# Shortening the layer-0 survey pipeline by one tile: new stage lags, a moved PSUM tile and reordered work on four engines

A Trainium2 kernel in raw Bass, reviewed for correctness before it was run.

## The reference

~~~python
import numpy as np
import jax
import jax.numpy as jnp
def _softmax(x, axis=-1):
    return jax.nn.softmax(x, axis=axis)
def _gelu(x):
    return jax.nn.gelu(x, approximate=True)
def _silu(x):
    return jax.nn.silu(x)
def _sigmoid(x):
    return jax.nn.sigmoid(x)
def _layernorm(x, axis=-1, eps=1e-05):
    m = jnp.mean(x, axis=axis, keepdims=True)
    v = jnp.var(x, axis=axis, keepdims=True)
    return (x - m) / jnp.sqrt(v + eps)
def _scatter_add(tgt, idx, src, axis=0):
    return tgt.at[idx].add(src)
def _segment_sum(src, seg, n):
    return jax.ops.segment_sum(src, seg, n)
kernel_name = 'mk_adj_preln_d2_adj_r2_6a01e2'
def setup_inputs(seed: int=0):
    np.random.seed(seed)
    _w = jnp.asarray
    def _rec_inputs():
        import jax
        import jax.numpy as jnp
        _gk = jax.random.key(seed)
        x = -0.0005207 + 1.001 * jax.random.normal(jax.random.fold_in(_gk, 1), (8192, 128), jnp.float32)
        _a = jax.random.bernoulli(jax.random.fold_in(_gk, 2), 0.000488281, (8192, 8192))
        _a = jnp.logical_or(_a, jnp.swapaxes(_a, -1, -2))
        _a = jnp.logical_or(_a, jnp.eye(8192, dtype=bool))
        adj = _a.astype(jnp.int32)
        return (x, adj)
    x, adj = _rec_inputs()
    def _L0_gnn_setup():
        import jax, jax.numpy as jnp
        import numpy as np
        ALPHA = 0.2
        NEG_INF = -9000000000000000.0
        key = jax.random.key(seed)
        k1, k2, k3, k4 = jax.random.split(key, 4)
        N, F_in, F_out = (4096, 128, 128)
        x = jax.random.normal(k1, (N, F_in), dtype=jnp.float32)
        adj = jax.random.randint(k2, (N, N), 0, 2, dtype=jnp.int32)
        W = jax.random.normal(k3, (F_in, F_out), dtype=jnp.float32) * (1.0 / np.sqrt(F_in))
        a = jax.random.normal(k4, (2 * F_out, 1), dtype=jnp.float32) * 0.05
        return {'x': x, 'adj': adj, 'W': W, 'a': a}
    _L0_gnn_all = _L0_gnn_setup()
    _L0_gnn_in = {k: v for k, v in _L0_gnn_all.items() if k in ('W', 'a')}
    del _L0_gnn_all
    def _L1_gnn_setup():
        import math
        import jax, jax.numpy as jnp
        import numpy as np
        N = 4096
        F_IN = 128
        F_OUT = 128
        key = jax.random.key(seed)
        ks = jax.random.split(key, 9)
        s = 1.0 / math.sqrt(F_IN)
        return {'x': jax.random.normal(ks[0], (N, F_IN), dtype=jnp.float32), 'adj': jax.random.randint(ks[1], (N, N), 0, 2, dtype=jnp.int32), 'Wq': jax.random.uniform(ks[2], (F_OUT, F_IN), jnp.float32, -s, s), 'bq': jax.random.uniform(ks[3], (F_OUT,), jnp.float32, -s, s), 'Wk': jax.random.uniform(ks[4], (F_OUT, F_IN), jnp.float32, -s, s), 'bk': jax.random.uniform(ks[5], (F_OUT,), jnp.float32, -s, s), 'Wv': jax.random.uniform(ks[6], (F_OUT, F_IN), jnp.float32, -s, s), 'bv': jax.random.uniform(ks[7], (F_OUT,), jnp.float32, -s, s)}
    _L1_gnn_all = _L1_gnn_setup()
    _L1_gnn_in = {k: v for k, v in _L1_gnn_all.items() if k in ('Wq', 'bq', 'Wk', 'bk', 'Wv', 'bv')}
    del _L1_gnn_all
    return {'x': x, 'adj': adj, 'L0_gnn_W': _L0_gnn_in['W'], 'L0_gnn_a': _L0_gnn_in['a'], 'L1_gnn_Wq': _L1_gnn_in['Wq'], 'L1_gnn_bq': _L1_gnn_in['bq'], 'L1_gnn_Wk': _L1_gnn_in['Wk'], 'L1_gnn_bk': _L1_gnn_in['bk'], 'L1_gnn_Wv': _L1_gnn_in['Wv'], 'L1_gnn_bv': _L1_gnn_in['bv']}
def reference(x, adj, L0_gnn_W, L0_gnn_a, L1_gnn_Wq, L1_gnn_bq, L1_gnn_Wk, L1_gnn_bk, L1_gnn_Wv, L1_gnn_bv):
    import jax
    import jax.numpy as jnp
    def _L0_gnn_ref(x, adj, W, a):
        import jax, jax.numpy as jnp
        import numpy as np
        ALPHA = 0.2
        NEG_INF = -9000000000000000.0
        h = x @ W
        F_out = h.shape[1]
        a1 = a[:F_out, 0]
        a2 = a[F_out:, 0]
        s1 = h @ a1
        s2 = h @ a2
        e = jax.nn.leaky_relu(s1[:, None] + s2[None, :], negative_slope=ALPHA)
        scores = jnp.where(adj > 0, e, NEG_INF)
        attention = jax.nn.softmax(scores, axis=1)
        h_prime = attention @ h
        return jax.nn.elu(h_prime)
    def _L1_gnn_ref(x, adj, Wq, bq, Wk, bk, Wv, bv):
        import math
        import jax, jax.numpy as jnp
        import numpy as np
        N = 4096
        F_IN = 128
        F_OUT = 128
        q = x @ Wq.T + bq
        k = x @ Wk.T + bk
        v = x @ Wv.T + bv
        d = q.shape[-1]
        scores = q @ k.T / jnp.sqrt(jnp.asarray(d, q.dtype))
        neg = jnp.asarray(-9000000000000000.0, scores.dtype)
        scores = jnp.where(adj > 0, scores, neg)
        attention = jax.nn.softmax(scores, axis=-1)
        att = attention @ v
        return jax.nn.elu(att)
    h = jnp.maximum(_layernorm(x, axis=-1), 0.0)
    x = x + _L0_gnn_ref(h, adj, L0_gnn_W, L0_gnn_a)
    h = jnp.maximum(_layernorm(x, axis=-1), 0.0)
    x = x + _L1_gnn_ref(h, adj, L1_gnn_Wq, L1_gnn_bq, L1_gnn_Wk, L1_gnn_bk, L1_gnn_Wv, L1_gnn_bv)
    return x
_drawn_inputs = setup_inputs
def setup_inputs(seed=0):
    import zlib
    import numpy as np
    out = dict(_drawn_inputs(seed))
    spreads = {}
    factors = {'L1_gnn_Wq': 4.857, 'L1_gnn_bq': 8.0, 'L1_gnn_Wk': 4.468, 'L1_gnn_bk': 8.0}
    for name, (base, spread) in spreads.items():
        noise = np.random.default_rng([zlib.crc32(name.encode()), seed]).standard_normal(out[name].shape)
        drawn = base * np.exp(spread * noise) if base else spread * noise
        out[name] = jnp.asarray(drawn.astype(out[name].dtype))
    for name, factor in factors.items():
        out[name] = (out[name] * factor).astype(out[name].dtype)
    return out
~~~

## The kernel before

This version passed the check below.

Parts that the change does not touch are left out, as marked.

~~~python
from contextlib import ExitStack
import concourse.bass as bass
from concourse import mybir
P = 128
F32 = mybir.dt.float32
F16 = mybir.dt.float16
BF16 = mybir.dt.bfloat16
I32 = mybir.dt.int32
U32 = mybir.dt.uint32
U16 = mybir.dt.uint16
ALU = mybir.AluOpType
ACT = mybir.ActivationFunctionType
AX = mybir.AxisListType
NEG = -9000000000000000.0
ALPHA = 0.2
EPS = 1e-05
SEGS = 16
PLACE = 64
PARTS = 8
WORDS = 8 * PARTS
DEPTH = 3
ROUND = 1.5 * 2 ** 29
SLOTS = 24
REGULAR = 6
OVER = SLOTS - REGULAR
OWN = 1 + REGULAR
CHUNKS = 3
ROWS = OWN + CHUNKS
QCOLS = CHUNKS * 128
GROUP = 4
QUARTERS = 4
WIDTH = 132
LISTED = 129
DEALT = 155
def two_layer_graph_attention(nc, x, adj, W, a, Wq, bq, Wk, bk, Wv, bv, out):
    N, D = x.shape
    assert D == P and N == SEGS * 512
    T = N // P
    G = T // GROUP
    SCALE = float(D) ** -0.5
    DE = D + 1
    QUARTER = N // QUARTERS
    x_tiles = x.rearrange("(t p) d -> p t d", p=P)
    out_tiles = out.rearrange("(t p) d -> p t d", p=P)
    col = lambda v: v.rearrange("(p o) -> p o", o=1)
    table0 = nc.dram_tensor("table0", [N + 1, WIDTH], F32, kind="Internal").ap()
    table1 = nc.dram_tensor("table1", [N + 1, D], F32, kind="Internal").ap()
    with ExitStack() as ctx:
        ARENA = 53000
        arena = ctx.enter_context(nc.sbuf_tensor("arena", [P, ARENA], F32))
        psum = ctx.enter_context(nc.psum_tensor("psum", [P, 8, 512], F32))
        sem = lambda name: ctx.enter_context(nc.semaphore(name))
        top = [0]
        def place(shape, dt=F32):
            count = 1
            for n in shape:
                count *= n
            words = -(-count * (2 if dt in (BF16, F16, U16) else 4) // 4)
            words += words % 2
            v = arena[:, top[0]:top[0] + words]
# ... lines 61 to 70 left out
        X = place([T, D])
# ... lines 72 to 109 left out
        S = place([2, 1 + SLOTS])
# ... lines 111 to 198 left out
        wpmax = place([QUARTERS])
        wnmax = place([1])
        wrsum = place([1])
        wrrec = place([1])
        wAT = place([P])
        wz = place([D])
        wzneg = place([D])
        wzexp = place([D])
        wzpos = place([D])
        bank = lambda n: psum[:, n, :]
        V = [bank(0), bank(1)]
        deal_ps = [bank(2 + k)[:, 0:CHUNKS * DEALT].rearrange("p (c k) -> p c k", c=CHUNKS) for k in range(2)]
        acc_ps = [bank(4), bank(5)]
        by_slot_ps = [bank(6)[:, 32 * k:32 * k + OVER] for k in range(2)]
        max_ps = [bank(6)[:, 64 + 8 * k:64 + 8 * k + CHUNKS] for k in range(2)]
        ends_ps = bank(7)[:, 0:2]
        bad_ps = bank(7)[0:1, 104:105]
        own_ps = [bank(k)[:, 0:CHUNKS * P].rearrange("p (c q) -> p c q", c=CHUNKS) for k in range(2)]
        uq_ps = [bank(2 + k)[:, 0:CHUNKS * DE].rearrange("p (c d) -> p c d", c=CHUNKS) for k in range(2)]
        h_col_ps = bank(7)[:, 0:P]
        u_ps = bank(7)[:, 128:128 + DE]
        accT_ps = [bank(4 + k)[:, 256:256 + P] for k in range(2)]
        o_ps = [bank(4 + k)[:, 384:384 + D] for k in range(2)]
        consts_in = sem("consts_in")
        x_in = [sem(f"x_in{k}") for k in range(4)]
        diag_in = sem("diag_in")
        pool_consts = sem("pool_consts")
        dve_consts = sem("dve_consts")
        spread_done = sem("spread_done")
        w_turned = sem("w_turned")
        w_turned_sb = sem("w_turned_sb")
# ... lines 230 to 335 left out
        w_at_done = sem("w_at_done")
        w_o_done = sem("w_o_done")
        w_z_done = sem("w_z_done")
        w_zneg_done = sem("w_zneg_done")
        w_zpos_done = sem("w_zpos_done")
        w_zexp_done = sem("w_zexp_done")
        w_y_done = sem("w_y_done")
        w_x_done = sem("w_x_done")
        WCH = 512
        WCHUNKS = N // WCH
        PER_QUARTER = max(QUARTER // WCH, 1)
        WTILES = WCH // P
        wpsS = [bank(0), bank(1)]
        wpsT = [bank(2), bank(3)]
        block = ctx.enter_context(nc.Block())
        PICK, LATE, DONE = 3, 6, 7
        PAIRS = T // 2
        UNITS = T // 2
        def live(t, lag):
            return not isinstance(t, int) or 0 <= t - lag < T
        def at_least(eng, what, n):
            if not isinstance(n, int) or n > 0:
                eng.wait_ge(what, n)
        def unrolled(body, end):
            for g in range(end):
                body(g)
        def bodies(eng, body, lo, hi, end):
            for g in range(lo):
                body(g)
            with eng.Fori(lo, hi) as g:
                body(g)
            for g in range(hi, end):
                body(g)
        def counted(eng, n, body):
            body(0, True)
            with eng.Fori(1, n) as i:
                body(i, False)
        def groups(eng, body):
            body(0, True, G == 1)
            with eng.Fori(1, G - 1) as g:
                body(g, False, False)
            body(G - 1, False, True)
        one = lambda v: v.rearrange("p (o k) -> p o k", o=1)
        @block.sync
        def _(sp):
# ... lines 381 to 393 left out
            def load_self(v, k):
                sp.dma_start(Gt[:, k, 0, :], table0[bass.ds(v * P + 1, P), :]).then_inc(self_in[k], 16)
            def load_group(g):
                for b in range(GROUP):
                    s = g * GROUP + b
                    if live(s, -2):
                        for q in range(QUARTERS):
                            sp.wait_ge(mask_done, QUARTERS * s + q + 1)
                            load_adj(s + 2, b % 2, q)
                    if isinstance(s, int) and s == 5:
                        sp.wait_ge(zeros_in, 32)
                        for k in range(4):
                            sp.wait_ge(table0_in[k], 16 * UNITS // 4)
                        load_self(0, 0)
                    if not isinstance(s, int) or 5 <= s < T + 4:
                        at_least(sp, summed, s - 7)
                        load_self(s - 4, b)
                    if b == 2 and (not isinstance(g, int) or 0 <= g - 3 < G):
                        sp.wait_ge(stage_done, (g - 2) * GROUP)
                        sp.dma_start(table1[1:N + 1, :].rearrange("(t p) d -> p t d", p=P)
                                     [:, bass.ds((g - 3) * GROUP, GROUP), :], stage[:, :, :]).then_inc(table1_in, 16)
            bodies(sp, load_group, 4, 15, 19)
            sp.wait_ge(flag_done, 1)
            whole = sp.value_load(flag[0:1, 0:1], min_val=0, max_val=1)
            with sp.If(whole > 0):
                sp.wait_ge(x_done, T)
                sp.wait_ge(stage_done, T)
                sp.wait_ge(table1_in, 16 * G)
                sp.dma_start(X[:, :, :], x_tiles).then_inc(w_x_again, 16)
                for layer in range(2):
                    def load_whole(t, first):
                        for q in range(QUARTERS):
                            if layer or not first:
                                sp.wait_ge(w_adj_used[q], t + layer * T)
                            elif q == 0:
                                sp.wait_ge(w_x_again, 16)
                            sp.dma_start(wadj[:, q, :], adj[bass.ds(t * P, P), q * QUARTER:(q + 1) * QUARTER])\
                              .then_inc(w_adj_in[q], 16)
                    counted(sp, T, load_whole)
# ... lines 433 to 435 left out
            with sp.Else():
                sp.wait_ge(table1_in, 16 * G)
                def write_out(g):
                    sp.wait_ge(x_done, T + (g + 1) * GROUP)
                    sp.dma_start(out_tiles[:, bass.ds(g * GROUP, GROUP), :], X[:, bass.ds(g * GROUP, GROUP), :])\
                      .then_inc(out_written, 16)
                def own_rows(g):
                    for b in range(GROUP):
                        t = g * GROUP + b
                        sp.wait_ge(summed, T + t - 3)
                        sp.dma_start(Gt[:, b, 0, 0:D], table1[bass.ds(t * P + 1, P), :]).then_inc(self_in[b], 16)
                    if not isinstance(g, int) or g >= 2:
                        write_out(g - 2)
# ... lines 449 to 453 left out
        def _(pool):
# ... lines 455 to 473 left out
            nc.gpsimd.iota(iota_q[:, :], pattern=[[P, CHUNKS]], base=0, channel_multiplier=1,
                           allow_small_or_imprecise_dtypes=True).then_inc(pool_consts, 1)
            pool.wait_ge(pool_consts, 15)
            pool.dma_start(table0[0:1, :], zeros).then_inc(zeros_in, 16)
# ... lines 478 to 485 left out
            for v in range(T):
                if v >= GROUP:
                    pool.wait_ge(summed, v - 3)
                pool.wait_ge(idx_done, v + 1)
                for c in range(ROWS - 1):
# ... lines 491 to 495 left out
            with pool.If(whole > 0):
                for layer in range(2):
                    with pool.Fori(0, WCHUNKS) as i:
                        pool.wait_ge(w_h_done, (i + 1) * WTILES + layer * T)
                        nc.gpsimd.tensor_copy(wH[:, bass.ds(i * WTILES, WTILES), :], wstage[:, :, :]).then_inc(w_h_kept, 1)
                    pool.wait_ge(w_ht_done, (layer + 1) * WCHUNKS)
                    def copy_rows(i, first):
                        if layer or not first:
                            pool.wait_ge(w_u_done, i + layer * T)
                        nc.gpsimd.tensor_copy(wrows[:, :], wHT[:, bass.ds(i * P, P)]).then_inc(w_rows_done, 1)
                    counted(pool, T, copy_rows)
            with pool.Else():
                pool.wait_ge(summed, T)
                nc.gpsimd.memset(Gt[:, :, :, D:DE], 1.0).then_inc(ones_in_rows, 1)
                pool.wait_ge(ones_in_rows, 1)
                pool.wait_ge(table1_in, 16 * G)
                for t in range(T):
                    pool.wait_ge(summed, T + t - 3)
                    for c in range(ROWS - 1):
                        pool.indirect_dma_start(Gt[:, t % GROUP, c + 1, 0:D], None, table1,
# ... lines 516 to 518 left out
        def _(dve):
# ... lines 520 to 525 left out
            nc.vector.tensor_copy(ident16[:, :], ident[:, :]).then_inc(dve_consts, 1)
            nc.vector.tensor_copy(upto[:, :], hT[:, 0, 0:P]).then_inc(dve_consts, 1)
            nc.vector.tensor_scalar(iota_odd[:, :], mine[:, 0, :], 2.0, 1.0, ALU.mult, ALU.add).then_inc(dve_consts, 1)
            nc.vector.tensor_scalar(place16[:, :], h_rows.rearrange("p a b d -> p (a b d)"), -(PLACE - 1) / 2, None, ALU.add)\
# ... lines 530 to 537 left out
            DVE_CONSTS = 9 + SEGS
# ... lines 539 to 597 left out
            def extract(t, b, n):
# ... lines 599 to 601 left out
                if n == PARTS - 1:
                    ins.then_inc(top_done, 1)
            DECODE = 11
            def decode(pair, k, tile):
                step = [0]
                def done(ins):
                    ins.then_inc(decoded, 1)
                    step[0] += 1
                def after(n):
                    dve.wait_ge(decoded, DECODE * pair + n)
                flat = words[:, k, :, :].rearrange("p n w -> p (n w)")
                high = lambda v: v.bitcast(U16).rearrange("p (n w h) -> p n w h", n=2, h=2)[:, :, :, 1]
                dve.wait_ge(top_done, tile + 2)
                done(nc.vector.tensor_scalar(moved[:, :], flat, ROUND, None, ALU.add))
                after(1)
# ... lines 617 to 643 left out
                assert step[0] == DECODE, step
            def list_tile(tile, pair):
                k, to = tile % 2, dealt[:, tile % GROUP, LISTED:LISTED + SLOTS]
                dve.wait_ge(decoded, DECODE * (pair + 1))
                nc.vector.max(cand[:, k, WORDS:WORDS + 8], second[:, :, k, :]).then_inc(second_done, 1)
                dve.wait_ge(second_done, tile + 1)
                now = cand[:, k, :]
                for n in range(SLOTS // 8):
                    nc.vector.max(to[:, 8 * n:8 * n + 8], now).then_inc(list_top, 1)
                    if n + 1 < SLOTS // 8:
# ... lines 654 to 656 left out
                        now = cand2[:, n, :]
            def count(tile, r, pair):
                at = bass.ds(tile, 2)
                dve.wait_ge(list_top, SLOTS // 8 * (tile + 2))
                nc.vector.tensor_scalar(is_listed[:, :, :], dealt[:, r:r + 2, LISTED:LISTED + SLOTS], 0.0, None, ALU.is_gt)\
                  .then_inc(count_done, 1)
                dve.wait_ge(count_done, 4 * pair + 1)
                nc.vector.tensor_reduce(count_all[:, at], is_listed[:, :, :], AX.X, ALU.add).then_inc(count_done, 1)
                dve.wait_ge(count_done, 4 * pair + 2)
                nc.vector.tensor_scalar(over16[:, :], count_all[:, at], -float(REGULAR), 0.0, ALU.add, ALU.max)\
                  .then_inc(count_done, 1)
                nc.vector.tensor_scalar(len_all[:, at], count_all[:, at], -float(REGULAR), 0.0, ALU.add, ALU.max)\
                  .then_inc(count_done, 1)
                nc.vector.tensor_copy(dealt[:, r:r + 2, P:DEALT:DEALT - 1 - P], self_s1[:, at, :]).then_inc(count_kept, 1)
            def split(tile, r, pair):
                at = bass.ds(tile, 2)
                dve.wait_ge(ends_done, pair + 1)
                nc.vector.tensor_tensor(dealt[:, r:r + 2, LISTED + SLOTS], ends_ps, over16[:, :], ALU.subtract).then_inc(split_done, 1)
                nc.vector.scalar_tensor_tensor(out=mid_all[:, at], in0=ends_ps, scalar=-2.0, in1=over16[:, :],
                                               op0=ALU.mult, op1=ALU.add).then_inc(split_done, 1)
                nc.vector.tensor_scalar(end_all[:, at], ends_ps, 1.0, None, ALU.mult).then_inc(split_done, 1)
            def mark(v, b):
                dve.wait_ge(dist_done, v + 1)
                nc.vector.tensor_scalar(mine[:, b, :], dist[:, b % 2, :], len_all[:, v:v + 1], None, ALU.is_lt)\
                  .then_inc(mine_done, 1)
            PICK_STEPS = 5
            def pick(v, b):
                ps = owned_list[:, b, :, :]
                at = bass.ds(v, 1)
# ... lines 686 to 721 left out
            def maxima(tt, k):
# ... lines 723 to 725 left out
                dve.wait_ge(s_done, 2 * tt + 2)
                nc.vector.tensor_reduce(neg_max[:, k, :], S[:, k, :], AX.X, ALU.max, negate=True).then_inc(max_done, 1)
            def below(tt, k):
                dve.wait_ge(max_spread, tt + 1)
# ... lines 730 to 743 left out
            def total(tt, k, width):
                dve.wait_ge(acc_done, tt + 1)
                dve.wait_ge(chained, OWN * (tt + 1))
                nc.vector.tensor_tensor(acc_sb[:, k, 0:width], acc_ps[k][:, 0:width], acc_sb[:, k, 0:width], ALU.add)\
                  .then_inc(summed, 1)
                dve.wait_ge(summed, tt + 1)
                nc.vector.reciprocal(rinv[:, k, :], acc_sb[:, k, width - 1:width]).then_inc(rinv_done, 1)
            def finish(w, tt, k):
# ... lines 752 to 759 left out
            def measure(w, b):
                dve.wait_ge(x_done, w + 1)
                nc.vector.bn_stats(stats[:, b, :], X[:, bass.ds(w, 1), :]).then_inc(stats_done, 1)
            def moments(g):
                def after(n):
# ... lines 765 to 775 left out
            def polish(g):
# ... lines 777 to 780 left out
                after(6)
                nc.vector.scalar_tensor_tensor(out=m_sq[:, :], in0=m_var[:, :], scalar=EPS, in1=m_sq[:, :],
                                               op0=ALU.add, op1=ALU.mult).then_inc(moment1, 1)
                after(7)
                nc.vector.tensor_scalar(m_sq[:, :], m_sq[:, :], -0.5, 1.5, ALU.mult, ALU.add).then_inc(moment1, 1)
                after(8)
                at_least(dve, stage_done, g * GROUP)
                nc.vector.tensor_tensor(m_rstd[:, :], m_root[:, :], m_sq[:, :], ALU.mult).then_inc(moment1, 1)
                after(9)
                nc.vector.scalar_tensor_tensor(out=m_shift[:, :], in0=m_sum[:, :], scalar=-0.5, in1=m_rstd[:, :],
                                               op0=ALU.mult, op1=ALU.mult).then_inc(shift_done, 1)
            def survey(g):
                for b in range(GROUP):
                    t = g * GROUP + b
                    u, v, w = t - LATE, t - PICK, t - DONE
                    if b % 2 and live(t, 3):
                        split(t - 3, (t - 3) % GROUP, (t - 3) // 2)
                    if live(t, -1):
                        at_least(dve, packed, t)
                        hide_diag(t + 1, (b + 1) % 2)
                    if live(t, LATE):
                        score0(u, u % 2, u % GROUP, u // GROUP + 1)
                    if live(t, DONE):
                        weigh(w, w % 2, w % GROUP)
                    if live(t, PICK):
                        mark(v, v % GROUP)
                    for n in range(PARTS):
                        if n < OWN and live(t, DONE):
                            add_slot(w, w % 2, w % GROUP, n, D + 3)
                        if live(t, 0):
                            extract(t, b, n)
                    if live(t, LATE):
                        maxima(u, u % 2)
                    if live(t, DONE):
                        total(w, w % 2, D + 3)
                    if t < 3:
                        for i in range(12 * t, min(12 * t + 12, UNITS)):
                            keep_turned(i)
                            if i:
                                keep_rows(i - 1)
                        if t == 2:
                            keep_rows(UNITS - 1)
                    if live(t, PICK):
                        pick(v, v % GROUP)
                    if live(t, 1):
                        pair = (t - 1) // 2
                        if b % 2:
                            decode(pair, pair % 2, t - 1)
                        list_tile(t - 1, pair)
                        if b % 2 == 0:
                            count(t - 2, (t - 2) % GROUP, pair)
                    if live(t, DONE):
                        finish(w, w, w % 2)
                        measure(w, w % GROUP)
                    if live(t, LATE):
                        below(u, u % 2)
                    if b == 3 and 0 <= g - 2 < G:
                        polish(g - 2)
                    if b == 2 and 0 <= g - 2 < G:
                        moments(g - 2)
                    if t == T + 3:
                        judge()
                    if t == T + 5:
                        dve.wait_ge(bad_summed, 1)
                        nc.vector.tensor_scalar(flag[0:1, :], bad_ps, 0.5, None, ALU.is_gt).then_inc(flag_done, 1)
            def judge():
                dve.wait_ge(mask_done, QUARTERS * T)
                dve.wait_ge(split_done, 3 * PAIRS)
                nc.vector.tensor_reduce(sums[:, :], sum_all[:, :, :], AX.X, ALU.add).then_inc(bad_done, 1)
                nc.vector.tensor_tensor(counts[:, :], count_all[:, :], self_s1[:, :, 0], ALU.add).then_inc(bad_done, 1)
                nc.vector.tensor_scalar(is_over[:, :], end_all[:, :], float(QCOLS), None, ALU.is_gt).then_inc(bad_done, 1)
                dve.wait_ge(bad_done, 2)
                nc.vector.tensor_tensor(sums[:, :], sums[:, :], counts[:, :], ALU.not_equal).then_inc(bad_done, 1)
                nc.vector.tensor_scalar(is_bare[:, :], counts[:, :], 1.0, None, ALU.is_lt).then_inc(bad_done, 1)
                dve.wait_ge(bad_done, 5)
                nc.vector.tensor_reduce(bad[:, 0:1], sums[:, :], AX.X, ALU.max).then_inc(bad_done, 1)
# ... lines 857 to 863 left out
            with dve.If(whole > 0):
                def moments(nth):
                    with dve.Fori(0, T) as i:
                        dve.sem_inc(in_step, 1)
                        nc.vector.bn_stats(stats_w[:, bass.ds(i, 1), :], X[:, bass.ds(i, 1), :]).then_inc(w_stats_done, 1)
                    dve.wait_ge(w_stats_done, nth * T)
                    nc.vector.tensor_tensor(gap_w[:, :], stats_w[:, :, 1], stats_w[:, :, 4], ALU.subtract).then_inc(w_gap_done, 1)
# ... lines 871 to 885 left out
                for layer in range(2):
# ... lines 887 to 892 left out
                    with dve.Fori(0, WCHUNKS) as i:
                        dve.wait_ge(w_h_turned, i + 1 + layer * WCHUNKS)
                        nc.vector.tensor_copy(wHT[:, bass.ds(i * WCH, WCH)], wpsT[0]).then_inc(w_ht_done, 1)
                    with dve.Fori(0, T) as i:
                        t = i + base
                        dve.wait_ge(w_u_done, t + 1)
                        nc.vector.tensor_scalar(wcbias[:, :], bank(7)[:, 0:1], mix_bias[:, layer, D:DE],
                                                1.0 if layer == 0 else SCALE, ALU.add, ALU.mult).then_inc(w_cbias_done, 1)
                        for q in range(QUARTERS):
                            piece = wS[:, q * QUARTER:(q + 1) * QUARTER]
# ... lines 903 to 995 left out
        def _(act):
            flat = adj.rearrange("n m -> (n m)")
            act.dma_start(diag[:, :], flat[0:N * N:N + 1].rearrange("(t p) -> p t", p=P),
                          allow_slow_non_contiguous=True).then_inc(diag_in, 16)
            act.preload_act_table_set("natural_log_exp_and_others")
            act.wait_ge(pool_consts, 15)
# ... lines 1002 to 1022 left out
            def post(tt, k, src):
                act.wait_ge(rinv_done, tt + 1)
                nc.scalar.activation(pos[:, k, :], src, ACT.Relu, scale=rinv[:, k, :])
                nc.scalar.activation(zexp[:, k, :], src, ACT.Exp, scale=rinv[:, k, :]).then_inc(post_done, 1)
            def prob_rows(tt, k):
                act.wait_ge(max_done, tt + 1)
                nc.scalar.activation(p10[:, k, 0:OWN], S[:, k, 0:OWN], ACT.Exp, bias=neg_max[:, k, :]).then_inc(p_done, 1)
            def prob_over(tt, k):
                act.wait_ge(gap_done, tt + 1)
                nc.scalar.activation(p10[:, k, OWN:ROWS], gap[:, k, :], ACT.Exp).then_inc(p_done, 1)
            def survey(g):
                for b in range(GROUP):
                    t = g * GROUP + b
                    u, v, w = t - LATE, t - PICK, t - DONE
                    def quarter(q):
                        m = t + 2 if q == 0 else t + 1
                        if m < T:
                            if q == 0:
                                act.wait_ge(packed, m - 1)
                            read_quarter(m, m % 2, q, m // 2 + 1)
                    if live(t, DONE):
                        prob_over(w, w % 2)
                    if live(t, PICK):
                        act.wait_ge(split_done, 3 * (v // 2 + 1))
                        at_least(act, mine_done, v - 1)
                        measure_spans(v)
                    quarter(1)
                    quarter(2)
                    if live(t, PICK):
                        act.wait_ge(deal_done, v + 1)
                        nc.scalar.activation(owned_list[:, v % GROUP, :, :], deal_ps[v % 2], ACT.Identity).then_inc(owned_done, 1)
                    if live(t, LATE):
                        prob_rows(u, u % 2)
                    if live(t, DONE):
                        post(w, w % 2, acc_sb[:, w % 2, 0:D])
                    quarter(3)
                    if t < 3:
                        for i in range(12 * t, min(12 * t + 12, UNITS)):
                            start_rows(i)
                    if b == 3 and 0 <= g - 2 < G:
                        act.wait_ge(moment1, 9 * (g - 2) + 5)
                        nc.scalar.activation(m_root[:, :], m_var[:, :], ACT.Ln, bias=eps[:, 0:1]).then_inc(root_done, 1)
                        act.wait_ge(root_done, 2 * (g - 2) + 1)
                        nc.scalar.activation(m_root[:, :], m_root[:, :], ACT.Exp, scale=-0.5).then_inc(root_done, 1)
                    if b < 2 and 0 <= g - 3 < G:
                        if b == 0:
                            act.wait_ge(shift_done, g - 2)
                            at_least(act, table1_in, 16 * (g - 3))
                        for n in (2 * b, 2 * b + 1):
                            nc.scalar.activation(stage[:, n:n + 1, :], X[:, bass.ds((g - 3) * GROUP + n, 1), :], ACT.Relu,
                                                 bias=m_shift[:, n:n + 1], scale=m_rstd[:, n:n + 1]).then_inc(stage_done, 1)
                    quarter(0)
            unrolled(survey, 19)
            act.wait_ge(flag_done, 1)
            whole = act.value_load(flag[0:1, 0:1], min_val=0, max_val=1)
            with act.If(whole > 0):
                def rows_h(m, to, signal):
                    nc.scalar.activation(to, X[:, bass.ds(m, 1), :], ACT.Relu, bias=shift_w[:, bass.ds(m, 1)],
                                         scale=rstd_w[:, bass.ds(m, 1)]).then_inc(signal, 1)
                for layer in range(2):
                    base = layer * T
                    def freed(i, layer=layer):
                        act.wait_ge(w_h_kept, i + layer * WCHUNKS)
                        act.wait_ge(w_h_turned, i + layer * WCHUNKS)
                    act.wait_ge(w_var_done, 2 * layer + 2)
                    nc.scalar.activation(sd_w[:, :], var_w[:, :], ACT.Sqrt, bias=eps[:, 0:1]).then_inc(w_sd_done, 1)
                    act.wait_ge(w_shift_done, layer + 1)
                    def stage_group(g, first, last):
                        if layer or not first:
                            freed(g)
                        for b in range(GROUP):
                            rows_h(g * GROUP + b, wstage[:, b:b + 1, :], w_h_done)
                    groups(act, stage_group)
                    with act.Fori(0, T) as i:
# ... lines 1097 to 1101 left out
                        for c in range(WCHUNKS):
                            act.wait_ge(w_s_done, WCHUNKS * t + c + 1)
                            nc.scalar.activation(wS[:, c * WCH:(c + 1) * WCH], wpsS[c % 2], ACT.Identity,
                                                 bias=wcbias[:, 0:1], scale=1.0 if layer == 0 else SCALE).then_inc(w_s_moved, 1)
                        act.wait_ge(w_nmax_done, t + 1)
                        nc.scalar.activation(wS[:, :], wS[:, :], ACT.Exp, bias=wnmax[:, 0:1], accum_out=wrsum[:, 0:1])\
# ... lines 1108 to 1159 left out
        def _(pe):
# ... lines 1161 to 1171 left out
            nc.tensor.matmul(bank(4)[:, 0:DE], wq_sb, wk_bk[:, :], start=True, stop=True)
            nc.tensor.matmul(bank(5)[:, 0:DE], spread[:, 0, :], wk_bk[:, :], start=True, stop=True).then_inc(mixed, 1)
            pe.wait_ge(dve_consts, 9 + SEGS)
            def pack(tile, k, segments):
                for s in segments:
                    if s % 4 == 0:
                        pe.wait_ge(mask_done, QUARTERS * tile + s // 4 + 1)
                    nc.tensor.matmul(V[k], shifted[:, s, :], mask[:, k, s * 512:(s + 1) * 512], start=(s == 0), stop=False)
            def pack_end(tile, k, n, seg):
# ... lines 1181 to 1183 left out
                nc.tensor.matmul(V[k][:, n * P:(n + 1) * P], hide, off_diag[:, k, :], start=False, stop=False)
                nc.tensor.matmul(V[k], ones16[0:1, :], place16[0:1, :], start=False, stop=True).then_inc(packed, 1)
            pack(0, 0, range(SEGS))
            pack_end(0, 0, 0, 0)
# ... lines 1188 to 1209 left out
            def spread_max(tt, k, r):
                pe.wait_ge(max_done, tt + 1)
                for c in range(CHUNKS):
                    last = nc.tensor.matmul(max_ps[k][:, c:c + 1], mine[:, r, c * P:(c + 1) * P], neg_max[:, k, :],
                                            start=True, stop=True)
                last.then_inc(max_spread, 1)
            def sum_up(tt, k, r, width):
                pe.wait_ge(weighted_done, tt + 1)
                for c in range(CHUNKS):
                    last = nc.tensor.matmul(acc_ps[k][:, 0:width], weighted[:, c, :], Gt[:, r, OWN + c, 0:width],
                                            start=(c == 0), stop=(c == CHUNKS - 1))
                last.then_inc(acc_done, 1)
            def survey(g):
                for b in range(GROUP):
                    t = g * GROUP + b
                    u, v, w = t - LATE, t - PICK, t - DONE
                    if live(t, LATE):
                        scatter(u, u % 2, u % GROUP)
                    if live(t, PICK):
                        pe.wait_ge(mine_done, v + 1)
                        at_least(pe, owned_done, v - 1)
                        for c in range(CHUNKS):
                            last = nc.tensor.matmul(deal_ps[v % 2][:, c, :], mine[:, v % GROUP, c * P:(c + 1) * P],
                                                    dealt[:, v % GROUP, :], start=True, stop=True)
                        last.then_inc(deal_done, 1)
                    if live(t, DONE):
                        at_least(pe, summed, w - 1)
                        sum_up(w, w % 2, w % GROUP, D + 3)
                    if live(t, -1):
                        at_least(pe, top_done, t)
                        pack(t + 1, (b + 1) % 2, range(0, 8))
                    if live(t, LATE):
                        spread_max(u, u % 2, u % GROUP)
                    if live(t, -1):
                        pack(t + 1, (b + 1) % 2, range(8, SEGS))
                        pack_end(t + 1, (b + 1) % 2, (b + 1) % GROUP, g + (b + 1) // GROUP)
                    if t < 3:
                        for i in range(12 * t, min(12 * t + 12, UNITS)):
                            turn_rows(i)
                            if i:
                                project_rows(i - 1)
                        if t == 2:
                            project_rows(UNITS - 1)
                    if b % 2 == 0 and live(t, 2):
                        pe.wait_ge(count_done, 4 * (t // 2))
                        nc.tensor.matmul(ends_ps, upto[:, :], over16[:, :], start=True, stop=True).then_inc(ends_done, 1)
                    if t == T + 4:
                        pe.wait_ge(bad_done, 9)
                        nc.tensor.matmul(bank(7)[:, 104:105], ones[:, 0:P], bad_row[:, :], start=True, stop=True)\
                          .then_inc(bad_summed, 1)
            unrolled(survey, 19)
            pe.wait_ge(flag_done, 1)
            whole = pe.value_load(flag[0:1, 0:1], min_val=0, max_val=1)
            with pe.If(whole > 0):
                for layer in range(2):
                    base = layer * T
                    def turn_chunk(i, first):
                        pe.wait_ge(w_h_done, (i + 1) * WTILES + base)
                        if layer or not first:
                            pe.wait_ge(w_ht_done, i + layer * WCHUNKS)
                        for n in range(WTILES):
# ... lines 1271 to 1275 left out
                    with pe.Fori(0, T) as i:
                        t = i + base
                        pe.wait_ge(w_rows_done, t + 1)
                        nc.tensor.matmul(bank(6)[:, 0:P], mix[:, layer, 0:D], wrows[:, :], start=True, stop=True)
                        nc.tensor.matmul(bank(7)[:, 0:1], wrows[:, :], mix[:, layer, D:DE], start=True, stop=True)\
                          .then_inc(w_u_done, 1)
                        pe.wait_ge(w_ut_done, t + 1)
# ... lines 1283 to 1310 left out
            with pe.Else():
                def attend(g):
                    for b in range(GROUP):
# ... lines 1314 to 1336 left out
                        if live(t, 4):
                            pe.wait_ge(accT_done, t - 3)
                            nc.tensor.matmul(o_ps[k], accT[:, k, :], proj[:, 1, :], start=True, stop=False)
                            nc.tensor.matmul(o_ps[k], ones[0:1, 0:P], bvrow[0:1, :], start=False, stop=True).then_inc(o_done, 1)
                        if live(t, 0):
                            pe.wait_ge(h_col_sb, t + 1)
                            nc.tensor.matmul(u_ps, h_col[:, b % 2, :], mix[:, 1, :], start=True, stop=True).then_inc(u_done, 1)
                        if live(t, 2):
                            spread_max(T + t - 2, k, r)
                unrolled(attend, G + 1)
_INS = ['x', 'adj', 'L0_gnn_W', 'L0_gnn_a', 'L1_gnn_Wq', 'L1_gnn_bq', 'L1_gnn_Wk', 'L1_gnn_bk', 'L1_gnn_Wv', 'L1_gnn_bv']
_OUTS = [((8192, 128), 'float32')]
def kernel(**inputs):
# ... lines 1350 to 1355 left out
    for name in _INS:
        a = _np.ascontiguousarray(inputs[name])
        arrays[f"in_{name}_dram"] = a
        args.append(nc.dram_tensor(f"in_{name}_dram", a.shape, _mybir.dt.from_np(a.dtype), kind="ExternalInput").ap())
    for i, (shape, dtype) in enumerate(_OUTS):
        dt = _mybir.dt.from_np(_np.dtype(dtype))
        args.append(nc.dram_tensor(f"out_{i}_dram", shape, dt, kind="ExternalOutput").ap())
# ... lines 1363 to 1366 left out
~~~

## The change

The change brings each tile through the layer-0 survey one step sooner, with `PICK, LATE, DONE = 2, 5, 6`. To make room, the list totals are turned into end positions and split earlier on the tensor and vector engines. `mark` is tucked between extraction steps, and the moments, polish and staging work moves one slot earlier. `ends_ps` moves to a free strip of bank 6, and the decode and listing of a pair are scheduled at the end of the trip so that other work can cover their latency.

~~~diff
--- before.py
+++ after.py
@@ -31,8 +31,9 @@
 QUARTERS = 4
 WIDTH = 132
 LISTED = 129
 DEALT = 155
+MARK = 4
 def two_layer_graph_attention(nc, x, adj, W, a, Wq, bq, Wk, bk, Wv, bv, out):
     N, D = x.shape
     assert D == P and N == SEGS * 512
     T = N // P
@@ -210,9 +211,9 @@
         deal_ps = [bank(2 + k)[:, 0:CHUNKS * DEALT].rearrange("p (c k) -> p c k", c=CHUNKS) for k in range(2)]
         acc_ps = [bank(4), bank(5)]
         by_slot_ps = [bank(6)[:, 32 * k:32 * k + OVER] for k in range(2)]
         max_ps = [bank(6)[:, 64 + 8 * k:64 + 8 * k + CHUNKS] for k in range(2)]
-        ends_ps = bank(7)[:, 0:2]
+        ends_ps = bank(6)[:, 96:98]
         bad_ps = bank(7)[0:1, 104:105]
         own_ps = [bank(k)[:, 0:CHUNKS * P].rearrange("p (c q) -> p c q", c=CHUNKS) for k in range(2)]
         uq_ps = [bank(2 + k)[:, 0:CHUNKS * DE].rearrange("p (c d) -> p c d", c=CHUNKS) for k in range(2)]
         h_col_ps = bank(7)[:, 0:P]
@@ -347,9 +348,9 @@
         WTILES = WCH // P
         wpsS = [bank(0), bank(1)]
         wpsT = [bank(2), bank(3)]
         block = ctx.enter_context(nc.Block())
-        PICK, LATE, DONE = 3, 6, 7
+        PICK, LATE, DONE = 2, 5, 6
         PAIRS = T // 2
         UNITS = T // 2
         def live(t, lag):
             return not isinstance(t, int) or 0 <= t - lag < T
@@ -407,9 +408,9 @@
                         load_self(0, 0)
                     if not isinstance(s, int) or 5 <= s < T + 4:
                         at_least(sp, summed, s - 7)
                         load_self(s - 4, b)
-                    if b == 2 and (not isinstance(g, int) or 0 <= g - 3 < G):
+                    if b == 1 and (not isinstance(g, int) or 0 <= g - 3 < G):
                         sp.wait_ge(stage_done, (g - 2) * GROUP)
                         sp.dma_start(table1[1:N + 1, :].rearrange("(t p) d -> p t d", p=P)
                                      [:, bass.ds((g - 3) * GROUP, GROUP), :], stage[:, :, :]).then_inc(table1_in, 16)
             bodies(sp, load_group, 4, 15, 19)
@@ -792,24 +793,24 @@
             def survey(g):
                 for b in range(GROUP):
                     t = g * GROUP + b
                     u, v, w = t - LATE, t - PICK, t - DONE
-                    if b % 2 and live(t, 3):
-                        split(t - 3, (t - 3) % GROUP, (t - 3) // 2)
                     if live(t, -1):
                         at_least(dve, packed, t)
                         hide_diag(t + 1, (b + 1) % 2)
                     if live(t, LATE):
                         score0(u, u % 2, u % GROUP, u // GROUP + 1)
                     if live(t, DONE):
                         weigh(w, w % 2, w % GROUP)
-                    if live(t, PICK):
-                        mark(v, v % GROUP)
+                    if b % 2 == 0 and live(t, PICK):
+                        split(v, v % GROUP, v // 2)
                     for n in range(PARTS):
                         if n < OWN and live(t, DONE):
                             add_slot(w, w % 2, w % GROUP, n, D + 3)
                         if live(t, 0):
                             extract(t, b, n)
+                        if n == MARK and live(t, PICK):
+                            mark(v, v % GROUP)
                     if live(t, LATE):
                         maxima(u, u % 2)
                     if live(t, DONE):
                         total(w, w % 2, D + 3)
@@ -819,26 +820,33 @@
                             if i:
                                 keep_rows(i - 1)
                         if t == 2:
                             keep_rows(UNITS - 1)
-                    if live(t, PICK):
-                        pick(v, v % GROUP)
                     if live(t, 1):
                         pair = (t - 1) // 2
                         if b % 2:
                             decode(pair, pair % 2, t - 1)
                         list_tile(t - 1, pair)
                         if b % 2 == 0:
                             count(t - 2, (t - 2) % GROUP, pair)
+                    if live(t, PICK):
+                        pick(v, v % GROUP)
                     if live(t, DONE):
                         finish(w, w, w % 2)
                         measure(w, w % GROUP)
                     if live(t, LATE):
                         below(u, u % 2)
-                    if b == 3 and 0 <= g - 2 < G:
+                    if b == 2 and 0 <= g - 2 < G:
                         polish(g - 2)
-                    if b == 2 and 0 <= g - 2 < G:
+                    if b == 1 and 0 <= g - 2 < G:
                         moments(g - 2)
+                    if b % 2 and live(t, 0):
+                        pair = t // 2
+                        decode(pair, pair % 2, t - 1)
+                        list_tile(t - 1, pair)
+                    if b % 2 == 0 and live(t, 1):
+                        list_tile(t - 1, pair)
+                        count(t - 2, (t - 2) % GROUP, pair)
                     if t == T + 3:
                         judge()
                     if t == T + 5:
                         dve.wait_ge(bad_summed, 1)
@@ -1041,13 +1049,13 @@
                                 act.wait_ge(packed, m - 1)
                             read_quarter(m, m % 2, q, m // 2 + 1)
                     if live(t, DONE):
                         prob_over(w, w % 2)
+                    quarter(1)
                     if live(t, PICK):
                         act.wait_ge(split_done, 3 * (v // 2 + 1))
                         at_least(act, mine_done, v - 1)
                         measure_spans(v)
-                    quarter(1)
                     quarter(2)
                     if live(t, PICK):
                         act.wait_ge(deal_done, v + 1)
                         nc.scalar.activation(owned_list[:, v % GROUP, :, :], deal_ps[v % 2], ACT.Identity).then_inc(owned_done, 1)
@@ -1058,19 +1066,20 @@
                     quarter(3)
                     if t < 3:
                         for i in range(12 * t, min(12 * t + 12, UNITS)):
                             start_rows(i)
-                    if b == 3 and 0 <= g - 2 < G:
+                    if b == 2 and 0 <= g - 2 < G:
                         act.wait_ge(moment1, 9 * (g - 2) + 5)
                         nc.scalar.activation(m_root[:, :], m_var[:, :], ACT.Ln, bias=eps[:, 0:1]).then_inc(root_done, 1)
                         act.wait_ge(root_done, 2 * (g - 2) + 1)
                         nc.scalar.activation(m_root[:, :], m_root[:, :], ACT.Exp, scale=-0.5).then_inc(root_done, 1)
-                    if b < 2 and 0 <= g - 3 < G:
-                        if b == 0:
-                            act.wait_ge(shift_done, g - 2)
-                            at_least(act, table1_in, 16 * (g - 3))
-                        for n in (2 * b, 2 * b + 1):
-                            nc.scalar.activation(stage[:, n:n + 1, :], X[:, bass.ds((g - 3) * GROUP + n, 1), :], ACT.Relu,
+                    f = g - 2 if b == 3 else g - 3
+                    if b in (0, 3) and 0 <= f < G:
+                        if b == 3:
+                            act.wait_ge(shift_done, f + 1)
+                            at_least(act, table1_in, 16 * f)
+                        for n in ((0, 1) if b == 3 else (2, 3)):
+                            nc.scalar.activation(stage[:, n:n + 1, :], X[:, bass.ds(f * GROUP + n, 1), :], ACT.Relu,
                                                  bias=m_shift[:, n:n + 1], scale=m_rstd[:, n:n + 1]).then_inc(stage_done, 1)
                     quarter(0)
             unrolled(survey, 19)
             act.wait_ge(flag_done, 1)
@@ -1224,21 +1233,24 @@
                     t = g * GROUP + b
                     u, v, w = t - LATE, t - PICK, t - DONE
                     if live(t, LATE):
                         scatter(u, u % 2, u % GROUP)
+                    if b % 2 == 0 and live(t, PICK):
+                        pe.wait_ge(count_done, 4 * (v // 2 + 1))
+                        nc.tensor.matmul(ends_ps, upto[:, :], over16[:, :], start=True, stop=True).then_inc(ends_done, 1)
+                    if live(t, DONE):
+                        at_least(pe, summed, w - 1)
+                        sum_up(w, w % 2, w % GROUP, D + 3)
+                    if live(t, -1):
+                        at_least(pe, top_done, t)
+                        pack(t + 1, (b + 1) % 2, range(0, 8))
                     if live(t, PICK):
                         pe.wait_ge(mine_done, v + 1)
                         at_least(pe, owned_done, v - 1)
                         for c in range(CHUNKS):
                             last = nc.tensor.matmul(deal_ps[v % 2][:, c, :], mine[:, v % GROUP, c * P:(c + 1) * P],
                                                     dealt[:, v % GROUP, :], start=True, stop=True)
                         last.then_inc(deal_done, 1)
-                    if live(t, DONE):
-                        at_least(pe, summed, w - 1)
-                        sum_up(w, w % 2, w % GROUP, D + 3)
-                    if live(t, -1):
-                        at_least(pe, top_done, t)
-                        pack(t + 1, (b + 1) % 2, range(0, 8))
                     if live(t, LATE):
                         spread_max(u, u % 2, u % GROUP)
                     if live(t, -1):
                         pack(t + 1, (b + 1) % 2, range(8, SEGS))
@@ -1249,11 +1261,8 @@
                             if i:
                                 project_rows(i - 1)
                         if t == 2:
                             project_rows(UNITS - 1)
-                    if b % 2 == 0 and live(t, 2):
-                        pe.wait_ge(count_done, 4 * (t // 2))
-                        nc.tensor.matmul(ends_ps, upto[:, :], over16[:, :], start=True, stop=True).then_inc(ends_done, 1)
                     if t == T + 4:
                         pe.wait_ge(bad_done, 9)
                         nc.tensor.matmul(bank(7)[:, 104:105], ones[:, 0:P], bad_row[:, :], start=True, stop=True)\
                           .then_inc(bad_summed, 1)
~~~

## The check

The check is the build for the chip, then a run in the instruction-level simulator with its race detector on. The run must end, and the outputs must be finite and agree with the reference within bounds. The ways it can end:

A. it passes
B. a data race: two accesses to the same memory (SBUF, PSUM or DRAM) that nothing orders, a PSUM bank conflict among them
C. a semaphore race: a wait that different increments can meet, or an increment or clear that is not ordered with a wait and can change what the wait sees
D. deadlock or hang: instructions wait on each other for ever, whether the build finds the cycle, the simulator stops, or the run times out
E. NaN or inf turns up in an output or on the way
F. wrong values: finite, but they differ from the reference by more than the check allows
G. a read of memory that was never written or still holds another tile's data, or an access out of bounds
H. the build refuses the kernel: no space, an operand or instruction that the hardware rules do not allow, or a check of the builder such as low-precision accumulation
I. the chip stops the program with an error

## The review, before the run

**Least trusted: decode, list and count in the vector survey.** The old block under `if live(t, 1):` is still there as context, with its `decode`, `list_tile` and `count`. The change adds the same three calls after `moments`. For odd t, `t // 2` equals `(t - 1) // 2`, so the second call handles the same pair and tile. Every pair is decoded, listed and counted twice.

Numbers for pair 0:
- At t=1 the first `decode(0, 0, 0)` raises `decoded` to 11. `list_tile(0, 0)` waits for 11.
- The second `decode(0, 0, 0)` follows in the same trip. Its first op waits only for `top_done >= 2`, already met, and rewrites `moved`.
- `after(1)` is `wait_ge(decoded, 1)`, but the semaphore already stands at 11. The next step can use `moved` with nothing ordering it after that write.
- Every later `after(n)` in the second pass is equally empty, and so is the 11 that the second `list_tile` waits for before it reads `second`.

The kernel puts a completion wait between all visible dependent ops of the vector engine. The Trainium skill (VectorE: DVE Perf Modes) says the pipeline drain does not make a same-engine read-after-write safe. A race detector should report this at t=1.

The surplus also accumulates. Pair 1 would start with `decoded` at 22 where its waits expect 11. A second `count` would rewrite `over16` after `count_done` had reached 4, while the PE may read it for `ends_ps`.

**Second fault: a cycle at t=2.**
- `split(0, 0, 0)` now runs at t=2, before any `count`, and waits for `ends_done >= 1`.
- The PE's ends matmul at t=2 waits for `count_done >= 4 * (0 // 2 + 1)`, which is 4.
- Both calls of `count(0, ...)` come after `split` in the vector stream of t=2, so `count_done` is still 0.

Neither engine can move. Before the change, `count` ran at t=2 and `split` at t=3. If the detector stayed silent or reported only at the end, this hang would be the first failure.

**Which comes first.** At t=1 the new lags are not live and the other engines do their old work, so nothing blocks the vector engine before the second decode. The race lies one trip earlier than the cycle.

**Checked and found sound**
- Bank 6 columns: `by_slot_ps` ends at 50, `max_ps` at 75, and `ends_ps` takes 96 to 98, so no columns overlap. The ends matmul is a single `start=True, stop=True` issued after `scatter`, in PE order. Cross-engine sharing of the bank is less certain because `scatter` is not shown.
- Moments: the last tile of group g-2 is w = 4g-5, measured at t = 4g+1, just before `moments` at b == 1. `polish` and the ACT root both move to b == 2, and their `moment1` and `root_done` counts are unchanged.
- Staging: ACT writes rows 0 and 1 at b == 3 and rows 2 and 3 at the next b == 0. `shift_done >= f + 1` and `table1_in >= 16 * f` guard the start. SP stores at b == 1 after `stage_done >= (g - 2) * GROUP`. The rewrite of `m_rstd` keeps its `stage_done` guard.
- `Gt` slots: `load_self(s - 4)` still waits for `summed >= s - 7`, which frees the slot of tile s-8.
- `mark` inside the extract loop keeps its wait on `dist_done`; the PE's deal still waits for `mine_done >= v + 1`.
- `pair` is bound in the added even-trip block because the old block sets it, so Python raises nothing. `assert step[0] == DECODE` counts per call and passes.

Chances: A 2%, B 55%, C 5%, D 35%, E 0.5%, F 1%, G 0.5%, H 1%, I 0%.
Forecast: B

## The result

The version failed with a data race.

~~~text
RaceCondition: Single-core race (core 0)
READ(arena) without proper synchronization with prior op WRITE(arena) which is DVE instruction #225, but this READ is only synchronized with DVE instructions through #223.
Prior Instruction I-4881 : DVE TensorScalarPtr wait:S[top_done]>=2 out=[dt.float32@arena_set+49564:[[53000, 128], [1, 128]]] in=[dt.float32@arena_set+49308:[[53000, 128], [1, 128]], 805306368] op0=AluOpType.add reverse0=False op1=AluOpType.bypass reverse1=False apply_transpose=False is_tensor_scalar_addr=False is_scalar_tensor_tensor=False is_tensor_tensor_scan=False negate_second_output=False  update:S[decoded]++1
Current Instruction I-4883 : DVE TensorScalarPtr wait:S[decoded]>=1 out=[dt.float32@arena_set+49692:[[53000, 128], [1, 128]]] in=[dt.float32@arena_set+49564:[[53000, 128], [1, 128]], -805306368] op0=AluOpType.add reverse0=False op1=AluOpType.bypass reverse1=False apply_transpose=False is_tensor_scalar_addr=False is_scalar_tensor_tensor=False is_tensor_tensor_scan=False negate_second_output=False  update:S[decoded]++1
~~~

## The repair

A later version passed the same check. Against the failing version:

~~~diff
--- before.py
+++ after.py
@@ -815,43 +815,35 @@
                     if live(t, DONE):
                         total(w, w % 2, D + 3)
                     if t < 3:
                         for i in range(12 * t, min(12 * t + 12, UNITS)):
                             keep_turned(i)
                             if i:
                                 keep_rows(i - 1)
                         if t == 2:
                             keep_rows(UNITS - 1)
-                    if live(t, 1):
-                        pair = (t - 1) // 2
-                        if b % 2:
-                            decode(pair, pair % 2, t - 1)
-                        list_tile(t - 1, pair)
-                        if b % 2 == 0:
-                            count(t - 2, (t - 2) % GROUP, pair)
                     if live(t, PICK):
                         pick(v, v % GROUP)
                     if live(t, DONE):
                         finish(w, w, w % 2)
                         measure(w, w % GROUP)
                     if live(t, LATE):
                         below(u, u % 2)
                     if b == 2 and 0 <= g - 2 < G:
                         polish(g - 2)
                     if b == 1 and 0 <= g - 2 < G:
                         moments(g - 2)
                     if b % 2 and live(t, 0):
                         pair = t // 2
                         decode(pair, pair % 2, t - 1)
                         list_tile(t - 1, pair)
-                    if b % 2 == 0 and live(t, 1):
-                        list_tile(t - 1, pair)
-                        count(t - 2, (t - 2) % GROUP, pair)
+                        list_tile(t, pair)
+                        count(t - 1, (t - 1) % GROUP, pair)
                     if t == T + 3:
                         judge()
                     if t == T + 5:
                         dve.wait_ge(bad_summed, 1)
                         nc.vector.tensor_scalar(flag[0:1, :], bad_ps, 0.5, None, ALU.is_gt).then_inc(flag_done, 1)
             def judge():
                 dve.wait_ge(mask_done, QUARTERS * T)
                 dve.wait_ge(split_done, 3 * PAIRS)
                 nc.vector.tensor_reduce(sums[:, :], sum_all[:, :, :], AX.X, ALU.add).then_inc(bad_done, 1)
~~~

## Which parts matter

Each of these was run through the same check:

- only the part of the repair at lines 846 to 848 (from `if b % 2 == 0 and live(t, 1):`) of the failing version: failed with a data race, as before

## Why

The vector survey of the failing version holds the decode and listing work twice. The old block, `if live(t, 1):` with `pair = (t - 1) // 2`, stayed in place. The change added a second block after `moments`, under `if b % 2 and live(t, 0):` with `pair = t // 2`. For odd t both formulas give the same pair, and both blocks call `decode(pair, pair % 2, t - 1)`.

Counted out for t = 1, which is g = 0, b = 1:
- The first `decode(0, 0, 0)` starts with `decoded` at 0. Its waits are `dve.wait_ge(decoded, DECODE * pair + n)`, so `after(1)` waits for 1, and only the write of `moved` can supply it. The call ends with `decoded` at 11.
- `list_tile(0, 0)` waits for 11 and goes on.
- `pick`, `finish`, `below`, `polish` and `moments` are not live, so the second `decode(0, 0, 0)` comes next. Its first op waits for `top_done >= 2`, already met, and writes `moved` again.
- Its `after(1)` is again a wait for 1. The semaphore has stood at 11 since the first call, so the wait proves nothing about the new write.

The message shows this. The prior op waits `S[top_done]>=2` and adds 805306368, which is `ROUND`, into offset 49564. That op is the write of `moved` for pair 0, whose call passes tile 0. The current op waits `S[decoded]>=1` and reads offset 49564. The wait value 1 is that of pair 0, step 1. In the first call that wait is exact, so the pair reported must belong to the second call. That the read is "only synchronized with DVE instructions through #223" fits: the waits in `list_tile` order earlier ops, and none orders #225.

The repair deletes the old block. Each pair is then decoded once, `decoded` stands at `DECODE * pair` when pair starts, and every `after(n)` again needs the first n ops of that same call. That cures the cause; no wait was added or loosened to quiet the check.

The repair's other part moves `list_tile(t, pair)` and `count(t - 1, (t - 1) % GROUP, pair)` into the odd trip. That part was run alone and failed with a data race as before, so the deletion is needed.

The deletion alone was not run. By reading, it would not build: `pair` is local to each call of `survey(g)`, and at t = 4 (b = 0) the remaining even block would use it unassigned.

The moved lines also answer a second fault, which the run did not report. In the vector stream of t = 2, `split(0, 0, 0)` stands before both calls of `count`. In the tensor stream of t = 2, the wait for `count_done` of 4 stands before the matmul that raises `ends_done`. So `split` waits for the matmul, and the matmul waits for a `count` queued behind `split`. With `count` in the odd trip, `count_done` reaches 4 at t = 1. No run shows this hang; it is inferred from the code.

The bank move of `ends_ps`, the new lags, `mark`, the staging and the ACT reordering are the same in the passing version, so they did not cause the failure.

## On a chip

The Trainium skill (VectorE: DVE Perf Modes) says a vector op reading what the previous vector op just wrote, with no semaphore between, can read stale data on trn2, so the hazard is real. Whether values would change is open: the second pass recomputes the same pair, and lines that might alter `moved` in between are left out. By the code, not run, the version would in any case hang at t = 2 on the cycle between `split` and the ends matmul.

## The review in hindsight

The review named the cause, the pair, the trip and the letter. The deciding step was to read the context lines of the diff as live code and evaluate both formulas for odd t: "For odd t, `t // 2` equals `(t - 1) // 2`". It then put numbers on the semaphore: 11 after the first pass, against a wait for 1. That matches the two instructions in the message.

It also found the cycle at t = 2 and placed it one trip after the race, which put B ahead of D. It noted why `pair` is bound in the even block, the very dependence that stops the deletion from standing alone.

One small flaw: it describes pair 1 starting with `decoded` at 22, and a second `count` rewriting `over16`, as consequences. Its own cycle blocks the vector engine at the t = 2 `split`, before either can happen.

## What to carry to other kernels

When a change moves a block in a software pipeline, check that the old copy is gone: read the unchanged lines of the diff as code that still runs, and evaluate old and new index formulas for the same trip. Absolute counts in waits are computed for steps that each run once; a repeated pass with the same counts finds the semaphore already high, and its waits prove nothing about the repeat. A wait between two dependent ops of the same engine still needs a count that cannot be reached before the earlier op completes.
